# A change to a kernel

A Trainium2 kernel in raw Bass. Each change is traced through the code before it is run; then its result is given, and at the end why.

## The reference

~~~python
import numpy as np
import jax
import jax.numpy as jnp
def _softmax(x, axis=-1):
    return jax.nn.softmax(x, axis=axis)
def _gelu(x):
    return jax.nn.gelu(x, approximate=True)
def _silu(x):
    return jax.nn.silu(x)
def _sigmoid(x):
    return jax.nn.sigmoid(x)
def _layernorm(x, axis=-1, eps=1e-5):
    m = jnp.mean(x, axis=axis, keepdims=True)
    v = jnp.var(x, axis=axis, keepdims=True)
    return (x - m) / jnp.sqrt(v + eps)
def _scatter_add(tgt, idx, src, axis=0):
    return tgt.at[idx].add(src)
def _segment_sum(src, seg, n):
    return jax.ops.segment_sum(src, seg, n)
kernel_name = 'mk_conv_seq_d1_conv_nhwc256_f00ea6'
def setup_inputs(seed: int = 0):
    np.random.seed(seed)
    _w = jnp.asarray
    def _rec_inputs():
        import jax
        import jax.numpy as jnp
        _gk = jax.random.key(seed)
        x = -0.0003929 + 0.9999 * jax.random.normal(jax.random.fold_in(_gk, 1), (16, 64, 64, 256), jnp.float32)
        return x
    x = _rec_inputs()
    def _L0_conv_setup():
        import jax, jax.numpy as jnp
        import numpy as np
        NUM_HEADS = 8
        KERNEL = 3
        def _arsinh_norm(x, w, b):
            return w * jnp.arcsinh(x) + b
        def _nbr_idx(L, k):
            start = jnp.clip(jnp.arange(L) - k // 2, 0, L - k)
            return start[:, None] + jnp.arange(k)
        def _na2d(x, qkv_w, qkv_b, proj_w, proj_b, num_heads=NUM_HEADS, k=KERNEL):
            B, H, W, C = x.shape
            hd = C // num_heads
            qkv = x @ qkv_w + qkv_b
            q, kk, v = jnp.split(qkv, 3, axis=-1)
            q = q.reshape(B, H, W, num_heads, hd) * hd ** (-0.5)
            kk = kk.reshape(B, H, W, num_heads, hd)
            v = v.reshape(B, H, W, num_heads, hd)
            ri = _nbr_idx(H, k)[:, None, :, None]
            ci = _nbr_idx(W, k)[None, :, None, :]
            nb_k = kk[:, ri, ci].reshape(B, H, W, k * k, num_heads, hd)
            nb_v = v[:, ri, ci].reshape(B, H, W, k * k, num_heads, hd)
            scores = jnp.einsum('bijnd,bijmnd->bijnm', q, nb_k)
            attn = jax.nn.softmax(scores, axis=-1)
            out = jnp.einsum('bijnm,bijmnd->bijnd', attn, nb_v).reshape(B, H, W, C)
            return out @ proj_w + proj_b
        key = jax.random.key(seed)
        ks = jax.random.split(key, 8)
        B, H, W, C = (16, 64, 64, 256)
        s = 0.02
        return {'h': jax.random.normal(ks[0], (B, H, W, C), dtype=jnp.float32), 'qkv_w': jax.random.normal(ks[1], (C, 3 * C), dtype=jnp.float32) * s, 'qkv_b': jnp.zeros((3 * C,), jnp.float32), 'proj_w': jax.random.normal(ks[2], (C, C), dtype=jnp.float32) * s, 'proj_b': jnp.zeros((C,), jnp.float32), 'n1_w': jnp.ones((C,), jnp.float32), 'n1_b': jnp.zeros((C,), jnp.float32), 'n2_w': jnp.ones((C,), jnp.float32), 'n2_b': jnp.zeros((C,), jnp.float32), 'mlp_w1': jax.random.normal(ks[3], (C, 2 * C), dtype=jnp.float32) * s, 'mlp_b1': jnp.zeros((2 * C,), jnp.float32), 'mlp_w2': jax.random.normal(ks[4], (2 * C, C), dtype=jnp.float32) * s, 'mlp_b2': jnp.zeros((C,), jnp.float32)}
    _L0_conv_all = _L0_conv_setup()
    _L0_conv_in = {k: v for k, v in _L0_conv_all.items() if k in ('qkv_w', 'qkv_b', 'proj_w', 'proj_b', 'n1_w', 'n1_b', 'n2_w', 'n2_b', 'mlp_w1', 'mlp_b1', 'mlp_w2', 'mlp_b2', )}
    del _L0_conv_all
    return {
        "x": x,
        "L0_conv_qkv_w": _L0_conv_in["qkv_w"],
        "L0_conv_qkv_b": _L0_conv_in["qkv_b"],
        "L0_conv_proj_w": _L0_conv_in["proj_w"],
        "L0_conv_proj_b": _L0_conv_in["proj_b"],
        "L0_conv_n1_w": _L0_conv_in["n1_w"],
        "L0_conv_n1_b": _L0_conv_in["n1_b"],
        "L0_conv_n2_w": _L0_conv_in["n2_w"],
        "L0_conv_n2_b": _L0_conv_in["n2_b"],
        "L0_conv_mlp_w1": _L0_conv_in["mlp_w1"],
        "L0_conv_mlp_b1": _L0_conv_in["mlp_b1"],
        "L0_conv_mlp_w2": _L0_conv_in["mlp_w2"],
        "L0_conv_mlp_b2": _L0_conv_in["mlp_b2"],
    }
def reference(x, L0_conv_qkv_w, L0_conv_qkv_b, L0_conv_proj_w, L0_conv_proj_b, L0_conv_n1_w, L0_conv_n1_b, L0_conv_n2_w, L0_conv_n2_b, L0_conv_mlp_w1, L0_conv_mlp_b1, L0_conv_mlp_w2, L0_conv_mlp_b2):
    import jax
    import jax.numpy as jnp
    def _L0_conv_ref(h, qkv_w, qkv_b, proj_w, proj_b, n1_w, n1_b, n2_w, n2_b, mlp_w1, mlp_b1, mlp_w2, mlp_b2):
        import jax, jax.numpy as jnp
        import numpy as np
        NUM_HEADS = 8
        KERNEL = 3
        def _arsinh_norm(x, w, b):
            return w * jnp.arcsinh(x) + b
        def _nbr_idx(L, k):
            start = jnp.clip(jnp.arange(L) - k // 2, 0, L - k)
            return start[:, None] + jnp.arange(k)
        def _na2d(x, qkv_w, qkv_b, proj_w, proj_b, num_heads=NUM_HEADS, k=KERNEL):
            B, H, W, C = x.shape
            hd = C // num_heads
            qkv = x @ qkv_w + qkv_b
            q, kk, v = jnp.split(qkv, 3, axis=-1)
            q = q.reshape(B, H, W, num_heads, hd) * hd ** (-0.5)
            kk = kk.reshape(B, H, W, num_heads, hd)
            v = v.reshape(B, H, W, num_heads, hd)
            ri = _nbr_idx(H, k)[:, None, :, None]
            ci = _nbr_idx(W, k)[None, :, None, :]
            nb_k = kk[:, ri, ci].reshape(B, H, W, k * k, num_heads, hd)
            nb_v = v[:, ri, ci].reshape(B, H, W, k * k, num_heads, hd)
            scores = jnp.einsum('bijnd,bijmnd->bijnm', q, nb_k)
            attn = jax.nn.softmax(scores, axis=-1)
            out = jnp.einsum('bijnm,bijmnd->bijnd', attn, nb_v).reshape(B, H, W, C)
            return out @ proj_w + proj_b
        h1 = _arsinh_norm(h, n1_w, n1_b)
        h = h + _na2d(h1, qkv_w, qkv_b, proj_w, proj_b)
        h2 = _arsinh_norm(h, n2_w, n2_b)
        ff = jax.nn.gelu(h2 @ mlp_w1 + mlp_b1, approximate=False) @ mlp_w2 + mlp_b2
        return h + ff
    def _gn(v, G=32, eps=1e-5):
        B_, H_, W_, C_ = v.shape
        g = v.reshape(B_, H_, W_, G, C_ // G)
        m = jnp.mean(g, axis=(1, 2, 4), keepdims=True)
        s = jnp.var(g, axis=(1, 2, 4), keepdims=True)
        return ((g - m) / jnp.sqrt(s + eps)).reshape(v.shape)
    def _ln_c(v, eps=1e-6):
        m = jnp.mean(v, axis=-1, keepdims=True)
        s = jnp.var(v, axis=-1, keepdims=True)
        return (v - m) / jnp.sqrt(s + eps)
    def _ln_t(v, eps=1e-5):
        m = jnp.mean(v, axis=-1, keepdims=True)
        s = jnp.var(v, axis=-1, keepdims=True)
        return (v - m) / jnp.sqrt(s + eps)
    def _to_tokens(v):
        B_, H_, W_, C_ = v.shape
        return v.reshape(B_, H_ * W_, C_)
    def _from_tokens(t, like):
        return t.reshape(like.shape)
    x = _L0_conv_ref(x, L0_conv_qkv_w, L0_conv_qkv_b, L0_conv_proj_w, L0_conv_proj_b, L0_conv_n1_w, L0_conv_n1_b, L0_conv_n2_w, L0_conv_n2_b, L0_conv_mlp_w1, L0_conv_mlp_b1, L0_conv_mlp_w2, L0_conv_mlp_b2)
    return x
_drawn_inputs = setup_inputs
def setup_inputs(seed=0):
    import zlib
    import numpy as np
    out = dict(_drawn_inputs(seed))
    spreads = {'L0_conv_qkv_b': (0.0, 0.1),
     'L0_conv_proj_b': (0.0, 0.1),
     'L0_conv_n1_w': (1.0, 0.6),
     'L0_conv_n1_b': (0.0, 0.779),
     'L0_conv_n2_w': (1.0, 0.6),
     'L0_conv_n2_b': (0.0, 0.8),
     'L0_conv_mlp_b1': (0.0, 0.351),
     'L0_conv_mlp_b2': (0.0, 0.1)}
    factors = {}
    for name, (base, spread) in spreads.items():
        noise = np.random.default_rng([zlib.crc32(name.encode()), seed]).standard_normal(out[name].shape)
        drawn = base * np.exp(spread * noise) if base else spread * noise
        out[name] = jnp.asarray(drawn.astype(out[name].dtype))
    for name, factor in factors.items():
        out[name] = (out[name] * factor).astype(out[name].dtype)
    return out
~~~

## The kernel

This version passes the check below. Parts that the changes do not touch are left out, as marked.

~~~python
from contextlib import ExitStack
import numpy as np
import concourse.bass as bass
from concourse import mybir
ALU = mybir.AluOpType
# ... lines 6 to 11 stand in the diff
IMAGES, SIDE, C = 16, 64, 256
HEADS = 8
HD = C // HEADS
HID = 2 * C
G = C // P
HPG = HEADS // G
PAIRS = HEADS // 2
TS = 8
WIN = TS + 2
NK = WIN * WIN
NQ = TS * TS
TILES = SIDE // TS
SLOTS = TILES // 2
BPI = SIDE // TS
BANDS = IMAGES * BPI
TOK = TS * SIDE
BLOCKS = TOK // P
PITCH = SIDE + 2
HALF = TOK // 2
VW = 2 * HD + 1
VROW = PAIRS * VW
# ... lines 33 to 42 stand in the diff
SIGN, MAGNITUDE = 0x80000000, 0x7FFFFFFF
# ... lines 44 to 51 stand in the diff
SETUP_QK, SETUP_V, SETUP_1, SETUP_P = 3, 4, 6, 7
MAXT_COLS = slice(PAIRS * NK, PAIRS * NK + P // 2)
MAX_COLS = slice(PAIRS * NK + P // 2, PAIRS * NK + P // 2 + HEADS)
# ... lines 55 to 57 left out
Q_BANK = [2, 0]
X_BANK = [1, 0]
# ... lines 60 to 74 stand in the diff
            first = min(max(TS * b + q - 1, 0), SIDE - 3)
            for r in range(WIN):
                if not first <= TS * b - 1 + r < first + 3:
                    query[b, r, :, :, q, :] = MASKED_Q
    for c in range(TILES):
        for q in range(TS):
            first = min(max(TS * c + q - 1, 0), SIDE - 3)
            for r in range(WIN):
                if not first <= TS * c - 1 + r < first + 3:
# ... lines 84 to 92 stand in the diff
          ident_c, ident16_c, key_marks_c, key_max_c, query_mask_c, out):
    x_rows = x.rearrange("i r j c -> (i r j) c")
    out_rows = out.rearrange("i r j c -> (i r j) c")
    v_rows = nc.dram_tensor("v_rows", (V_ROWS, 2 * VROW), F16).ap()
    with ExitStack() as ctx:
        def sb(name, shape, dt):
            return ctx.enter_context(nc.sbuf_tensor(name, shape, dt))
        def sem(name):
# ... lines 101 to 107 stand in the diff
        w2_hi, w2_lo = sb("w2_hi", [P, MT, C], F16), sb("w2_lo", [P, MT, C], F16)
        n1w, n1b = sb("n1w", [P, G], F32), sb("n1b", [P, G], F32)
        n2w, n2b = sb("n2w", [P, G], F32), sb("n2b", [P, G], F32)
        bv_in, bv = sb("bv_in", [P, 2], F32), sb("bv", [P, 2], F32)
        b1_in, b1 = sb("b1_in", [P, MT], F32), sb("b1", [P, MT], F32)
        bqk_in, bqk = sb("bqk_in", [P, 2 * G], F32), sb("bqk", [P, 2 * G], F32)
        bp_in, bp = sb("bp_in", [P, G], F32), sb("bp", [P, G], F32)
        b2 = sb("b2", [P, C], F32)
        xin = sb("xin", [P, BLOCKS, C], F32)
        xT = [sb(f"xT{i}", [P, G, TOK], F32) for i in range(XT)]
        a_hi, a_lo = sb("a_hi", [P, G, TOK], F16), sb("a_lo", [P, G, TOK], F16)
        k_nat = sb("k_nat", [P, 2, G, TS, PITCH], F16)
# ... lines 120 to 133 stand in the diff
        o_lo = [sb(f"o_lo{i}", [P, 2, TOK], F16) for i in range(2)]
        ln1_s, ln1_u = sb("ln1_s", [P, G * TOK], F32), sb("ln1_u", [P, G * TOK], F32)
        ln2_s, ln2_u = sb("ln2_s", [P, G * TOK], F32), sb("ln2_u", [P, G * TOK], F32)
        h = [sb(f"h{i}", [P, G, TOK], F32) for i in range(2)]
        b_hi, b_lo = sb("b_hi", [P, G, TOK], F16), sb("b_lo", [P, G, TOK], F16)
        g32 = sb("g32", [P, MT, TOK], F32)
        g_hi, g_lo = sb("g_hi", [P, MT, TOK], F16), sb("g_lo", [P, MT, TOK], F16)
        y = [sb(f"y{i}", [P, 2, C], F32) for i in range(2)]
        stage = keys[:].rearrange("p i k -> p (i k)").bitcast(F32)
        W_AT = {"qkv": (0, G, 3 * C), "proj": (G * 3 * C, 2, C), "w1": (G * 3 * C + 2 * C, G, HID),
                "w2": (G * 3 * C + 2 * C + G * HID, MT, C)}
        W_END = G * 3 * C + 2 * C + G * HID + MT * C
        def staged(name):
            at, n, m = W_AT[name]
            return stage[:, at:at + n * m]
        def staged3(name):
            at, n, m = W_AT[name]
            return staged(name).rearrange("p (n m) -> p n m", m=m)
        wqkv, wproj, w1, w2 = (staged3(n) for n in ("qkv", "proj", "w1", "w2"))
        wscaled = stage[:, W_END:W_END + G * 3 * C]
# ... lines 154 to 160 stand in the diff
        pe_x, pe_q, pe_k, pe_v, pe_proj, pe_m1, pe_m2 = (
            sem("pe_" + s) for s in ("x", "q", "k", "v", "proj", "m1", "m2"))
        pe_s, pe_max, pe_st, pe_av, pe_ot = (sem("pe_" + s) for s in ("s", "max", "st", "av", "ot"))
        xT_ready, h_ready, abs1, abs2, sum1, sum2 = (sem("dve_" + s) for s in ("xT", "h", "abs1", "abs2", "sum1", "sum2"))
        asinh1, asinh2, y_ready = (sem("dve_" + s) for s in ("asinh1", "asinh2", "y"))
        q_lo_ready, k_lo_ready, v_lo_ready, o_lo_ready = (sem("dve_" + s) for s in ("q_lo", "k_lo", "v_lo", "o_lo"))
        max32_ready, max_hi_ready, max_ready, maxrow_ready = (
            sem("dve_" + s) for s in ("max32", "max_hi", "max", "maxrow"))
        recip_ready, norm_ready = sem("dve_recip"), sem("dve_norm")
        sq1, ln1a, root1, log1, sq2, ln2a, root2, log2 = (
            sem("act_" + s) for s in ("sq1", "ln1a", "root1", "log1", "sq2", "ln2a", "root2", "log2"))
        q_hi_ready, k_hi_ready, v_hi_ready, o_hi_ready, gelu_ready, prob_ready, p_hi_ready = (
            sem("act_" + s) for s in ("q_hi", "k_hi", "v_hi", "o_hi", "gelu", "prob", "p_hi"))
        a_hi_ready, a_lo_ready, b_hi_ready, b_lo_ready, g_hi_ready, g_lo_ready, p_lo_ready = (
            sem("pool_" + s) for s in ("a_hi", "a_lo", "b_hi", "b_lo", "g_hi", "g_lo", "p_lo"))
        win_main = sem("act_win_main")
        win_bottom, win_top = sem("pool_win_bottom"), sem("pool_win_top")
        block = ctx.enter_context(nc.Block())
        def flat2(t):
            return t[:].rearrange("p g n -> p (g n)")
# ... lines 181 to 187 stand in the diff
            return ps[:, TURN_BANK[half], :].rearrange("p (c e q) -> p c e q", e=2, q=NQ)
        def key_window(par, head, c):
# ... lines 190 to 196 stand in the diff
            return max(t * per + n, 0) if isinstance(t, int) else t * per + n
        def landed(band, dmas):
            return (band // 2) * (16 * dmas) + 16 * dmas if has(band) else 0
        def run(step, first):
            for t in range(first, BANDS + 2):
                step(t, t % XT)
# ... lines 203 to 209 stand in the diff
                (n1w[:], n1_w.rearrange("(g p) -> p g", p=P)), (n1b[:], n1_b.rearrange("(g p) -> p g", p=P)),
                (n2w[:], n2_w.rearrange("(g p) -> p g", p=P)), (n2b[:], n2_b.rearrange("(g p) -> p g", p=P)),
# ... lines 212 to 216 left out
            wp = proj_w.rearrange("(p e d) n -> p d e n", p=PAIRS, e=2)
            bvp = qkv_b[2 * C:3 * C].rearrange("(p e d) -> p d e", p=PAIRS, e=2)
            for p in range(PAIRS):
                loads.append((wproj[HD * p:HD * p + HD], wp[p]))
                loads.append((bv_in[HD * p:HD * p + HD], bvp[p]))
            assert len(loads) == N_LOADS
            def load_x(t):
                sp.dma_start(xin[:], x_rows[bass.ds(t * TOK, TOK)].rearrange("(k p) c -> p k c", p=P)).then_inc(x_in, 16)
            sp.dma_start(ident[:], ident_c).then_inc(ident_in, 16)
            load_x(0)
            for to, of in loads:
# ... lines 228 to 250 stand in the diff
            def store_v(t):
                sp.wait_ge(v_lo_ready, signals(t, 2, 2))
                rows = v_rows[bass.ds(t * TOK + PAD_ROWS, TOK)]
# ... lines 254 to 262 stand in the diff
            def store_y(t, n):
                sp.wait_ge(y_ready, signals(t, 2, n + 1))
                dst = out_rows[bass.ds(t * TOK + n * 2 * P, 2 * P)]
# ... lines 266 to 272 stand in the diff
            for par in range(2):
# ... lines 274 to 317 stand in the diff
            for n in range(2):
                sp.wait_ge(y_out[n], 16 * BANDS)
        @block.tensor
        def _(pe):
            def mm(o, a, b, start=False, stop=False):
                return pe.matmul(o, a, b, start=start, stop=stop, skip_group_check=True)
            def three(o, a_parts, b_parts, start, stop):
                (ah, al), (bh, bl) = a_parts, b_parts
                mm(o, ah, bh, start=start)
                mm(o, ah, bl)
                return mm(o, al, bh, stop=stop)
            def x_transposes(t, g):
# ... lines 330 to 335 left out
                else:
                    pe.wait_ge(q_lo_ready, signals(t - 1, G, 2))
# ... lines 338 to 371 left out
            def v_product(t, n):
                if n == 0:
                    pe.wait_ge(q_lo_ready, signals(t, G, 1))
# ... lines 375 to 436 left out
            def mlp_out(t, par, n):
# ... lines 438 to 445 left out
                elif has(t + 4):
                    pe.wait_ge(q_lo_ready, signals(t + 4, G, 2))
                elif has(t + 1):
                    pe.wait_ge(h_ready, signals(t + 1, G, 1))
                for k in range(2):
                    tok = slice((2 * n + k) * P, (2 * n + k + 1) * P)
                    o = ps[:, OUT_BANK[n], k * C:(k + 1) * C]
# ... lines 453 to 459 left out
            def scores(t, par, k):
                pe.wait_ge(maxrow_ready, signals(t, SLOTS, k))
                if k == 0:
                    pe.wait_ge(q_in[par], landed(t, Q_DMAS))
                    pe.wait_ge(k_in[par], landed(t, K_DMAS))
                for n in range(2):
# ... lines 466 to 489 stand in the diff
                    pe.wait_ge(v_in[par], landed(t, TILES))
                pe.wait_ge(norm_ready, signals(t, TILES, c))
                pe.wait_ge(p_lo_ready, signals(t, TILES, c + 1))
                b = c % 2
                for p in range(PAIRS):
                    o = ps[:, B_AV, p * VW:(p + 1) * VW]
                    ph, pl = (q[b][0:NK, p * P:(p + 1) * P] for q in (p_hi, p_lo))
                    s = three(o, (ph, pl), (v_win[par][:, c, 0, p, :], v_win[par][:, c, 1, p, :]), p == 0, True)
                s.then_inc(pe_av, 1)
            def setup():
                pe.wait_ge(w_in, 16 * N_LOADS)
                for n in range(2 * G):
                    for g in range(G):
                        mm(ps[:, SETUP_QK, n:n + 1], wqkv[:, g, n * P:(n + 1) * P], n1b[:, g:g + 1],
# ... lines 504 to 522 left out
            def opening(t):
# ... lines 524 to 526 left out
                elif t == -1:
                    pe.wait_ge(v_lo_ready, signals(0, 2, 2))
                    pe.wait_ge(q_lo_ready, signals(0, G, 2))
# ... lines 530 to 533 left out
                if t > -3:
# ... lines 535 to 543 left out
                    q_matmuls(1)
                    pe.wait_ge(q_lo_ready, signals(t + 2, G, 1))
# ... lines 546 to 552 stand in the diff
                    scores_t(0, 0, 1)
            def step(t, u):
                par = u % 2
                att, pre, post, fin, fill = has(t), has(t + 2), has(t - 1), has(t - 2), has(t + 3)
# ... lines 557 to 571 stand in the diff
                        q_product(t + 2, 1)
                    if k == 2 and fin:
                        mlp_out(t - 2, par, 0)
# ... lines 575 to 584 stand in the diff
                    if k == 1 and fill:
                        x_transposes(t + 3, 0)
                    if k == 1 and pre:
# ... lines 588 to 590 left out
                    if k == 1 and pre:
# ... lines 592 to 594 left out
                    if k == 2 and att:
# ... lines 596 to 609 left out
        def _(v):
            def zero(ap, value=0.0):
                v.memset(ap, value).then_inc(zeroed, 1)
# ... lines 613 to 626 left out
            def setup():
                v.wait_ge(w_in, 16 * N_LOADS)
# ... lines 629 to 649 left out
                v.memset(keys[:, :, HEADS * TILES * NK:KROW], 0.0).then_inc(keys_zeroed, 1)
            def x_from_transposes(t, u, g):
                v.wait_ge(pe_x, signals(t, G, g + 1))
                v.tensor_scalar(xT[u][:, g, :], ps[:, X_BANK[g], :], WS, None, ALU.mult).then_inc(xT_ready, 1)
            def magnitude(out, of, s):
                v.tensor_single_scalar(out.bitcast(U32), of.bitcast(U32), MAGNITUDE, ALU.bitwise_and).then_inc(s, 1)
            def magnitude_plus_root(u, root, s):
                v.scalar_tensor_tensor(out=u, in0=u, scalar=INV, in1=root, op0=ALU.mult, op1=ALU.add).then_inc(s, 1)
# ... lines 658 to 687 left out
            def q_low(t, par, g):
                v.wait_ge(q_hi_ready, signals(t, G, g + 1))
                v.scalar_tensor_tensor(
                    out=q_nat[par][:, 1, g].rearrange("p c q -> p (c q)"), in0=ps[:, Q_BANK[g], :], scalar=bqk[:, g:g + 1],
                    in1=q_nat[par][:, 0, g].rearrange("p c q -> p (c q)"),
                    op0=ALU.add, op1=ALU.subtract).then_inc(q_lo_ready, 1)
            def k_low(t, g):
                v.wait_ge(k_hi_ready, signals(t, G, g + 1))
                v.scalar_tensor_tensor(
                    out=k_nat[:, 1, g, :, 1:1 + SIDE], in0=rows_of(ps[:, K_BANK[g], :]), scalar=bqk[:, G + g:G + g + 1],
                    in1=k_nat[:, 0, g, :, 1:1 + SIDE], op0=ALU.add, op1=ALU.subtract).then_inc(k_lo_ready, 1)
            def v_low(t, n):
                v.wait_ge(v_hi_ready, signals(t, 2, n + 1))
                part = slice(2 * PAIRS * n, 2 * PAIRS * (n + 1))
                v.scalar_tensor_tensor(
                    out=v_nat[:, 1, part, 0:2 * HD], in0=ps[:, V_BANK[n], :].rearrange("p (a d) -> p a d", d=2 * HD),
                    scalar=INV, in1=v_nat[:, 0, part, 0:2 * HD], op0=ALU.mult, op1=ALU.subtract).then_inc(v_lo_ready, 1)
            def o_low(t, par, half):
                v.wait_ge(o_hi_ready, signals(t, 2, half + 1))
                v.tensor_tensor(turned(o_lo[par], half), turn_bank(half), turned(o_hi[par], half),
                                ALU.subtract).then_inc(o_lo_ready, 1)
            def result(t, n):
                v.wait_ge(pe_m2, signals(t, 2, n + 1))
                v.wait_ge(y_out[n], signals(t, 16, 0))
                v.scalar_tensor_tensor(out=y[n][:], in0=ps[:, OUT_BANK[n], :].rearrange("p (k c) -> p k c", c=C), scalar=INV,
                                       in1=b2[:].rearrange("p (a c) -> p a c", a=1).to_broadcast([P, 2, C]),
                                       op0=ALU.mult, op1=ALU.add).then_inc(y_ready, 1)
            def maximum(t, k):
                v.wait_ge(pe_s, signals(t, SLOTS, k + 1))
                v.tensor_reduce(maxima_of_pair(),
                                ps[:, B_S:B_S + 2, 0:PAIRS * NK].rearrange("p n (a k) -> p n a k", k=NK),
# ... lines 719 to 734 stand in the diff
                v.reciprocal(recip[c % 2][:], av[:, :, 2 * HD:VW]).then_inc(recip_ready, 1)
            def normalise(t, c):
                av = ps[:, B_AV, 0:VROW].rearrange("p (a w) -> p a w", w=VW)
                v.wait_ge(recip_ready, signals(t, TILES, c + 1))
                v.wait_ge(pe_ot, signals(t - 1, 2, c // (TILES // 2) + 1))
                for e in range(2):
                    r = slice(NQ * e, NQ * e + NQ)
                    s = v.tensor_tensor(o_norm[r, c], av[r, :, HD * e:HD * e + HD],
                                        recip[c % 2][r].to_broadcast([NQ, PAIRS, HD]), ALU.mult)
# ... lines 744 to 773 left out
            def step(t, u):
                par, old = u % 2, 1 - u % 2
                att, pre, post, fin, fill = has(t), has(t + 2), has(t - 1), has(t - 2), has(t + 3)
                for k in range(SLOTS):
                    ta, ka = (t, k + 1) if k + 1 < SLOTS else (t + 1, 0)
                    more = has(ta)
                    if more:
                        maximum(ta, ka)
                        maximum_high(ta, ka)
                        maximum_low(ta, ka)
                    if k == 0 and post:
                        o_low(t - 1, old, 1)
                    if k == 0 and pre:
                        k_low(t + 2, 0)
                    if k == 1 and pre:
# ... lines 789 to 792 left out
                        magnitude1(t + 3, (u + 3) % XT)
                    if k == 3 and att:
# ... lines 795 to 805 stand in the diff
                        h_from_projection(t - 1, old, (u - 1) % XT, 0)
                        h_from_projection(t - 1, old, (u - 1) % XT, 1)
                    if k == 1 and pre:
# ... lines 809 to 814 left out
                    if k == 1 and pre:
# ... lines 816 to 820 left out
                    if att:
# ... lines 822 to 825 left out
                    if k == 1 and pre:
                        v_low(t + 2, 1)
# ... lines 828 to 836 stand in the diff
        @block.scalar
        def _(act):
            log_exp_set, gelu_set = "natural_log_exp_and_others", "gelu_and_others"
            act.preload_act_table_set(log_exp_set)
            def square(s, of, sq):
                act.activation(s, of, ACT.Square, scale=INV).then_inc(sq, 1)
# ... lines 843 to 862 left out
            def q_high(t, par, g):
                act.wait_ge(pe_q, signals(t, G, g + 1))
                if g == 0:
                    act.wait_ge(q_in[par], landed(t - 2, Q_DMAS))
                act.activation(q_nat[par][:, 0, g].rearrange("p c q -> p (c q)"), ps[:, Q_BANK[g], :],
                               ACT.Identity, bias=bqk[:, g:g + 1]).then_inc(q_hi_ready, 1)
            def k_high(t, g):
                act.wait_ge(pe_k, signals(t, G, g + 1))
                if g == 0:
                    act.wait_ge(win_main, signals(t - 1, 1, 1))
# ... lines 873 to 875 left out
            def windows_main(t, par, lo):
# ... lines 877 to 881 left out
                for g in range(G):
                    a = k_nat[:, lo, g]
                    rows = bass.AP(a.tensor, a.offset, [list(a.ap[0]), [TS, TILES], [PITCH, TS], [1, WIN]])
                    to = k_win[par][:, lo, g].rearrange("p c (r j) -> p c r j", j=WIN)
                    s = act.activation(to[:, :, 1:1 + TS], rows, ACT.Copy)
                if lo == 1:
                    s.then_inc(win_main, 1)
            def v_high(t, n):
                act.wait_ge(pe_v, signals(t, 2, n + 1))
                if n == 0:
                    act.wait_ge(v_out, signals(t, 16 * V_DMAS, 0))
                part = slice(2 * PAIRS * n, 2 * PAIRS * (n + 1))
# ... lines 894 to 900 left out
            def probabilities(t, c):
                b = c % 2
                act.wait_ge(pe_st, signals(t, TILES, c + 1))
                act.wait_ge(p_lo_ready, signals(t, TILES, c - 1))
                act.activation(prob[b][0:NK], ps[0:NK, B_ST + b, :], ACT.Exp, scale=INV * INV).then_inc(prob_ready, 1)
                act.activation(p_hi[b][0:NK], ps[0:NK, B_ST + b, :], ACT.Exp, scale=INV * INV).then_inc(p_hi_ready, 1)
# ... lines 907 to 914 left out
            def opening(t):
# ... lines 916 to 920 left out
                else:
                    if t == -2:
                        act.wait_ge(zeroed, N_ZERO)
# ... lines 924 to 933 left out
            def step(t, u):
                par, old = u % 2, 1 - u % 2
                att, pre, post, fill = has(t), has(t + 2), has(t - 1), has(t + 3)
# ... lines 937 to 975 left out
        def _(pool):
            def p_low(t, c):
                pool.wait_ge(p_hi_ready, signals(t, TILES, c + 1))
                pool.wait_ge(pe_av, signals(t, TILES, c - 1))
                b = c % 2
                pool.tensor_tensor(p_lo[b][0:NK], prob[b][0:NK], p_hi[b][0:NK], ALU.subtract).then_inc(p_lo_ready, 1)
            def a_parts(t):
                pool.wait_ge(asinh1, signals(t, 1, 1))
                pool.wait_ge(pe_v, signals(t - 1, 2, 2))
                for g in range(G):
                    pool.tensor_copy(a_hi[:, g, :], ln1_u[:, g * TOK:(g + 1) * TOK]).then_inc(a_hi_ready, 1)
                    pool.wait_ge(a_hi_ready, signals(t, G, g + 1))
                    pool.tensor_tensor(a_lo[:, g, :], ln1_u[:, g * TOK:(g + 1) * TOK], a_hi[:, g, :],
                                       ALU.subtract).then_inc(a_lo_ready, 1)
            def b_parts(t):
                pool.wait_ge(asinh2, signals(t, 1, 1))
                pool.wait_ge(pe_m1, signals(t - 1, MT, MT))
                for g in range(G):
                    pool.tensor_copy(b_hi[:, g, :], ln2_u[:, g * TOK:(g + 1) * TOK]).then_inc(b_hi_ready, 1)
                    pool.wait_ge(b_hi_ready, signals(t, G, g + 1))
                    pool.tensor_tensor(b_lo[:, g, :], ln2_u[:, g * TOK:(g + 1) * TOK], b_hi[:, g, :],
                                       ALU.subtract).then_inc(b_lo_ready, 1)
            def g_parts(t, ms):
                pool.wait_ge(gelu_ready, signals(t, MT, ms[-1] + 1))
                pool.wait_ge(pe_m2, signals(t - 1, 2, 2))
                for m in ms:
                    pool.tensor_copy(g_hi[:, m, :], g32[:, m, :]).then_inc(g_hi_ready, 1)
                    pool.wait_ge(g_hi_ready, signals(t, MT, m + 1))
                    pool.tensor_tensor(g_lo[:, m, :], g32[:, m, :], g_hi[:, m, :], ALU.subtract).then_inc(g_lo_ready, 1)
# ... lines 1005 to 1009 left out
            def windows_bottom(t, par):
# ... lines 1011 to 1014 left out
                s.then_inc(win_bottom, 1)
# ... lines 1016 to 1021 left out
            def step(t, u):
                par, old = u % 2, 1 - u % 2
                att, pre, post, fin, fill = has(t), has(t + 2), has(t - 1), has(t - 2), has(t + 3)
# ... lines 1025 to 1041 left out
            pool.wait_ge(zeroed, N_ZERO)
# ... lines 1043 to 1057 left out
~~~

## The check

Each version is built for the chip and then run in the instruction-level simulator with its race detector on. The run must end, and the outputs must be finite and agree with the reference within bounds. A version can fail by a data race, a semaphore race, a deadlock, NaN or inf, wrong values, a read of memory that it has not written, or a refusal by the build. The simulator fills memory that was never written with NaN and refuses most reads of bytes that still belong to an earlier tile.

## Change 1, to the kernel above

~~~diff
--- before.py
+++ after.py
@@ -6,6 +6,7 @@
 ACT = mybir.ActivationFunctionType
 F32 = mybir.dt.float32
 F16 = mybir.dt.float16
+BF16 = mybir.dt.bfloat16
 U32 = mybir.dt.uint32
 AX = mybir.AxisListType
 P = 128
@@ -33,10 +34,8 @@
 MT = HID // P
 WS = 16.0
 INV = 1.0 / WS
+M0 = 32
 MASK0 = 3 * HD
-MAX0 = MASK0 + 2 * WIN
-MAX_ROWS = 2 * PAIRS
-MAX_SCALE = 2.0 ** -15
 KPAD = P - NK
 KROW = HEADS * TILES * NK + KPAD
 MASKED_Q, MASKED_K = -32768.0, 32768.0
@@ -44,8 +43,8 @@
 PAD_ROWS = SIDE + 1
 V_ROWS = PAD_ROWS + IMAGES * SIDE * SIDE + PAD_ROWS
 XT = 4
-N_LOADS = 12 + 2 * PAIRS
-N_ZERO = 9
+N_LOADS = 13 + 2 * PAIRS
+N_ZERO = 11
 V_BV, V_ALL = 8, 23
 Q_DMAS, K_DMAS, V_DMAS = 3 * HPG + 1, 3 * HPG, 2
 B_S, B_ST, B_AV = 3, 5, 7
@@ -60,15 +59,18 @@
 V_BANK = [2, 1]
 OUT_BANK = [2, 0]
 IN_BANK = [2, 0, 1, 2]
+def bfloat16_bits(a):
+    return (np.ascontiguousarray(a, np.float32).view(np.uint32) >> 16).astype(np.uint16)
 def constants():
     ident = np.eye(P, dtype=np.float32)
     marks = np.zeros((2 * WIN, WIN, WIN), np.float16)
     for r in range(WIN):
         marks[r, r, :] = MASKED_K
         marks[WIN + r, :, r] = MASKED_K
-    key_max = np.zeros((2, PAIRS, PAIRS, 2, TILES * NK), np.float16)
-    for p in range(PAIRS):
-        key_max[:, p, p] = -1.0 / MAX_SCALE
+    key_max = np.zeros((P, 2, PAIRS, P), np.float32)
+    for n in range(2):
+        for p in range(PAIRS):
+            key_max[[M0 + PAIRS * n + p, M0 + HEADS + PAIRS * n + p], n, p, :NK] = -1.0
     query = np.zeros((BPI, 2 * WIN, HEADS, TILES, TS, TS), np.float16)
     for b in range(BPI):
         for q in range(TS):
@@ -84,9 +86,9 @@
                     query[:, WIN + r, :, c, :, q] = MASKED_Q
     return {
         "ident": ident,
-        "ident16": np.eye(P, dtype=np.float16),
+        "ident16": bfloat16_bits(np.eye(P)),
         "key_marks": marks.reshape(2 * WIN, NK),
-        "key_max": key_max.reshape(MAX_ROWS, HEADS * TILES * NK),
+        "key_max": bfloat16_bits(key_max.reshape(P, 2 * PAIRS * P)),
         "query_mask": query.reshape(BPI, 2 * WIN, HEADS * TILES * NQ),
     }
 def build(nc, x, qkv_w, qkv_b, proj_w, proj_b, n1_w, n1_b, n2_w, n2_b, mlp_w1, mlp_b1, mlp_w2, mlp_b2,
@@ -101,7 +103,8 @@
             return ctx.enter_context(nc.semaphore(name))
         ps = ctx.enter_context(nc.psum_tensor("ps", [P, 8, 512], F32))
         ident = sb("ident", [P, P], F32)
-        ident16 = sb("ident16", [P, P], F16)
+        ident16 = sb("ident16", [P, P], BF16)
+        key_max = sb("key_max", [P, 2 * PAIRS, P], BF16)
         wqkv_hi, wqkv_lo = sb("wqkv_hi", [P, G, 3 * C], F16), sb("wqkv_lo", [P, G, 3 * C], F16)
         wproj_hi, wproj_lo = sb("wproj_hi", [P, 2, C], F16), sb("wproj_lo", [P, 2, C], F16)
         w1_hi, w1_lo = sb("w1_hi", [P, G, HID], F16), sb("w1_lo", [P, G, HID], F16)
@@ -120,14 +123,14 @@
         k_win = [sb(f"k_win{i}", [P, 2, G, TILES, NK], F16) for i in range(2)]
         keys = sb("keys", [P, 2, KROW], F16)
         q_nat = [sb(f"q_nat{i}", [P, 2, G, TILES, NQ], F16) for i in range(2)]
-        queries = [sb(f"queries{i}", [P, G, HPG, TILES, NQ], F16) for i in range(2)]
+        queries = [sb(f"queries{i}", [P, HPG, G, TILES, NQ], F16) for i in range(2)]
         v_nat = sb("v_nat", [P, 2, BLOCKS * PAIRS, VW], F16)
         v_win = [sb(f"v_win{i}", [NK, TILES, 2, PAIRS, VW], F16) for i in range(2)]
         prob = [sb(f"prob{i}", [P, 512], F32) for i in range(2)]
         p_hi = [sb(f"p_hi{i}", [P, 512], F16) for i in range(2)]
         p_lo = [sb(f"p_lo{i}", [P, 512], F16) for i in range(2)]
-        maxima = [sb(f"maxima{i}", [P, 2, P], F16) for i in range(2)]
-        max_row = [sb(f"max_row{i}", [MAX_ROWS, 2, 2 * NQ], F16) for i in range(2)]
+        maxima = [sb(f"maxima{i}", [P, P], BF16) for i in range(2)]
+        max_row = [sb(f"max_row{i}", [P, P], BF16) for i in range(2)]
         recip = [sb(f"recip{i}", [P, PAIRS, 1], F32) for i in range(2)]
         o_norm = sb("o_norm", [P, TILES, PAIRS, HD], F32)
         o_hi = [sb(f"o_hi{i}", [P, 2, TOK], F16) for i in range(2)]
@@ -154,7 +157,6 @@
         ident_in, w_in, pads_in, marks_in, x_in, v_out = sem("ident_in"), sem("w_in"), sem("pads_in"), sem("marks_in"), sem("x_in"), sem("v_out")
         q_in = [sem("q_in0"), sem("q_in1")]
         k_in = [sem("k_in0"), sem("k_in1")]
-        max_in = sem("max_in")
         v_in = [sem("v_in0"), sem("v_in1")]
         y_out = [sem("y_out0"), sem("y_out1")]
         zeroed, setup_v, setup_pe, keys_zeroed = sem("zeroed"), sem("setup_v"), sem("setup_pe"), sem("keys_zeroed")
@@ -181,7 +183,7 @@
         def rows_of(ap):
             return ap.rearrange("p (i j) -> p i j", j=SIDE)
         def maxima_of_pair():
-            return ps[:, B_S, MAX_COLS].rearrange("p (n a) -> p n a", n=2)
+            return ps[:, B_S, MAX_COLS]
         def turned(o, half):
             return o[:, :, half * HALF:(half + 1) * HALF].rearrange("p e (c q) -> p c e q", q=NQ)
         def turn_bank(half):
@@ -190,7 +192,7 @@
             at = (head * TILES + c) * NK
             return keys[:, par, at:at + P]
         def query_tile(par, head, c):
-            return queries[par][:, head // HPG, head % HPG, c, :]
+            return queries[par][:, head % HPG, head // HPG, c, :]
         def has(band):
             return not isinstance(band, int) or 0 <= band < BANDS
         def signals(t, per, n):
@@ -203,7 +205,8 @@
         @block.sync
         def _(sp):
             loads = [
-                (ident16[:], ident16_c),
+                (ident16[:], ident16_c.bitcast(BF16)),
+                (key_max[:].rearrange("p a k -> p (a k)"), key_max_c.bitcast(BF16)),
                 (wqkv, qkv_w.rearrange("(g p) n -> p g n", p=P)),
                 (w1, mlp_w1.rearrange("(g p) n -> p g n", p=P)),
                 (w2, mlp_w2.rearrange("(m p) n -> p m n", p=P)),
@@ -228,23 +231,22 @@
                 sp.dma_start(to, of, allow_slow_non_contiguous=True).then_inc(w_in, 16)
             sp.wait_ge(pe_x, signals(0, G, G))
             load_x(1)
-            def place_queries(t, par, n):
+            def place_queries(t, par, b):
+                sp.wait_ge(q_lo_ready, signals(t, G, G))
+                sp.wait_ge(pe_st, signals(t - 2, TILES, TILES))
                 for part, lo in enumerate((0, 0, 1)):
-                    sp.dma_start(queries[par][HD * part:HD * part + HD, :, n].rearrange("d g c q -> d g (c q)"),
-                                 q_nat[par][HD * n:HD * n + HD, lo].rearrange("d g c q -> d g (c q)")
-                                 ).then_inc(q_in[par], 16)
-            def place_query_masks(par, b):
-                sp.dma_start(queries[par][MASK0:MASK0 + 2 * WIN].rearrange("k g n c q -> k (g n c q)"),
+                    for n in range(HPG):
+                        sp.dma_start(queries[par][HD * part:HD * part + HD, n].rearrange("d g c q -> d (g c q)"),
+                                     q_nat[par][HD * n:HD * n + HD, lo].rearrange("d g c q -> d (g c q)")
+                                     ).then_inc(q_in[par], 16)
+                sp.dma_start(queries[par][MASK0:MASK0 + 2 * WIN].rearrange("k n g c q -> k (n g c q)"),
                              query_mask_c[b]).then_inc(q_in[par], 16)
-            def place_maxima(t, par, k):
-                sp.wait_ge(maxrow_ready, signals(t, SLOTS, k + 1))
-                for e in range(2):
-                    to = queries[par][MAX0:MAX0 + MAX_ROWS].rearrange("r g (m e) c q -> r e (g m) (c q)", e=2)
-                    of = max_row[k % 2][0:MAX_ROWS, e].rearrange("r (a z) -> r a z", a=1).to_broadcast([MAX_ROWS, PAIRS, 2 * NQ])
-                    sp.dma_start(to[:, e, :, 2 * k * NQ:(2 * k + 2) * NQ], of).then_inc(max_in, 16)
-            def place_keys(t, par, ns):
-                for n in ns:
-                    for part, lo in enumerate((0, 1, 0)):
+            def place_keys(t, par):
+                sp.wait_ge(win_main, signals(t, 1, 1))
+                if has(t + 1):
+                    sp.wait_ge(win_bottom, signals(t, 1, 1))
+                for part, lo in enumerate((0, 1, 0)):
+                    for n in range(HPG):
                         to = keys[HD * part:HD * part + HD, par, 0:HEADS * TILES * NK].rearrange("d (g n k) -> d g n k", g=G, n=HPG)
                         sp.dma_start(to[:, :, n], k_win[par][HD * n:HD * n + HD, lo].rearrange("d g c k -> d g (c k)")
                                      ).then_inc(k_in[par], 16)
@@ -254,9 +256,11 @@
                 for lo in range(2):
                     sp.dma_start(rows[:, lo * VROW:(lo + 1) * VROW].rearrange("(k p) w -> p k w", p=P),
                                  v_nat[:, lo].rearrange("p (k a) w -> p k (a w)", a=PAIRS)).then_inc(v_out, 16)
-            def gather_v(t, par, cs):
+            def gather_v(t, par):
+                sp.wait_ge(pe_av, signals(t - 2, TILES, TILES))
+                sp.wait_ge(v_out, signals(t + 1, 16 * V_DMAS, 16 * V_DMAS if has(t + 1) else 0))
                 rows = v_rows[bass.ds(t * TOK, 2 * PAD_ROWS + TOK)]
-                for c in cs:
+                for c in range(TILES):
                     window = bass.AP(rows.tensor, rows.offset + c * TS * 2 * VROW,
                                      [[SIDE * 2 * VROW, WIN], [2 * VROW, WIN], [1, 2 * VROW]])
                     sp.dma_start(v_win[par][:, c].rearrange("k l a w -> k (l a w)"), window).then_inc(v_in[par], 16)
@@ -266,7 +270,7 @@
                 sp.dma_start(dst.rearrange("(k p) c -> p k c", p=P), y[n][:]).then_inc(y_out[n], 16)
             sp.wait_ge(zeroed, N_ZERO)
             for at in (0, V_ROWS - PAD_ROWS):
-                sp.dma_start(v_rows[at:at + PAD_ROWS], queries[0][0:PAD_ROWS].rearrange("p g n c q -> p (g n c q)")[:, 0:2 * VROW]
+                sp.dma_start(v_rows[at:at + PAD_ROWS], queries[0][0:PAD_ROWS].rearrange("p n g c q -> p (n g c q)")[:, 0:2 * VROW]
                              ).then_inc(pads_in, 16)
             sp.wait_ge(pads_in, 32)
             sp.wait_ge(keys_zeroed, 1)
@@ -274,44 +278,20 @@
                 windows = keys[MASK0:MASK0 + 2 * WIN, par, 0:HEADS * TILES * NK].rearrange("p (n k) -> p n k", k=NK)
                 marks = bass.AP(key_marks_c.tensor, key_marks_c.offset, [[NK, 2 * WIN], [0, HEADS * TILES], [1, NK]])
                 sp.dma_start(windows, marks).then_inc(marks_in, 16)
-                sp.dma_start(keys[MAX0:MAX0 + MAX_ROWS, par, 0:HEADS * TILES * NK], key_max_c).then_inc(marks_in, 16)
             def step(t, u):
                 par = u % 2
-                att, soon = has(t), has(t + 1)
-                if soon:
-                    sp.wait_ge(q_lo_ready, signals(t + 1, G, G))
-                    sp.wait_ge(pe_st, signals(t - 1, TILES, TILES))
-                    place_queries(t + 1, 1 - par, 0)
-                    place_queries(t + 1, 1 - par, 1)
-                if att:
-                    place_maxima(t, par, 1)
-                if soon:
-                    place_queries(t + 1, 1 - par, 2)
-                    place_queries(t + 1, 1 - par, 3)
-                    place_query_masks(1 - par, (t + 1) % BPI)
-                    sp.wait_ge(win_main, signals(t + 1, 1, 1))
-                    if has(t + 2):
-                        sp.wait_ge(win_bottom, signals(t + 1, 1, 1))
-                    place_keys(t + 1, 1 - par, (0,))
-                if att:
-                    place_maxima(t, par, 2)
-                if soon:
-                    place_keys(t + 1, 1 - par, (1, 2, 3))
+                if has(t + 1):
+                    place_queries(t + 1, 1 - par, (t + 1) % BPI)
+                    place_keys(t + 1, 1 - par)
                 if has(t + 4):
                     sp.wait_ge(pe_x, signals(t + 3, G, G))
                     load_x(t + 4)
                 if has(t + 2):
                     store_v(t + 2)
-                if att:
-                    place_maxima(t, par, 3)
                 if has(t - 2):
                     store_y(t - 2, 0)
-                if soon:
-                    sp.wait_ge(pe_av, signals(t - 1, TILES, TILES))
-                    sp.wait_ge(v_out, signals(t + 2, 16 * V_DMAS, 16 * V_DMAS if has(t + 2) else 0))
-                    gather_v(t + 1, 1 - par, range(0, TILES // 2))
-                    place_maxima(t + 1, 1 - par, 0)
-                    gather_v(t + 1, 1 - par, range(TILES // 2, TILES))
+                if has(t + 1):
+                    gather_v(t + 1, 1 - par)
                 if has(t - 2):
                     store_y(t - 2, 1)
             run(step, -2)
@@ -466,24 +446,26 @@
                     c = 2 * k + n
                     for p in range(PAIRS):
                         for e in range(2):
-                            s = mm(ps[NQ * e:NQ * e + NQ, B_S + n, p * NK:(p + 1) * NK], query_tile(par, 2 * p + e, c)[0:MAX0],
-                                   key_window(par, 2 * p + e, c)[0:MAX0, 0:NK], start=(p == 0), stop=True)
+                            s = mm(ps[NQ * e:NQ * e + NQ, B_S + n, p * NK:(p + 1) * NK], query_tile(par, 2 * p + e, c),
+                                   key_window(par, 2 * p + e, c)[:, 0:NK], start=(p == 0), stop=True)
                 s.then_inc(pe_s, 1)
             def max_rows(t, k):
                 pe.wait_ge(max_ready, signals(t, SLOTS, k + 1))
-                for n in range(2):
-                    s = pe.transpose(ps[:, B_S + n, MAXT_COLS].bitcast(F16), maxima[k % 2][:, n], ident16[:])
-                s.then_inc(pe_max, 1)
+                pe.transpose(ps[:, B_S, MAXT_COLS].bitcast(BF16), maxima[k % 2][:], ident16[:]).then_inc(pe_max, 1)
             def scores_t(t, par, c):
-                if c % 2 == 0:
-                    pe.wait_ge(max_in, signals(t, 32 * SLOTS, 32 * (c // 2 + 1)))
                 pe.wait_ge(p_hi_ready, signals(t, TILES, c - 1))
-                r = slice(0, MAX0 + MAX_ROWS)
                 for p in range(PAIRS):
                     for e in range(2):
                         at = (2 * p + e) * NQ
-                        s = mm(ps[:, B_ST + c % 2, at:at + NQ], key_window(par, 2 * p + e, c)[r],
-                               query_tile(par, 2 * p + e, c)[r], start=(p == 0 and e == 0), stop=True)
+                        mm(ps[:, B_ST + c % 2, at:at + NQ], key_window(par, 2 * p + e, c),
+                           query_tile(par, 2 * p + e, c), start=(p == 0 and e == 0))
+            def subtract_max(t, c):
+                k = c // 2
+                if c % 2 == 0:
+                    pe.wait_ge(maxrow_ready, signals(t, SLOTS, k + 1))
+                for p in range(PAIRS):
+                    s = mm(ps[:, B_ST + c % 2, p * P:(p + 1) * P], key_max[:, (c % 2) * PAIRS + p, :], max_row[k % 2][:],
+                           stop=True)
                 s.then_inc(pe_st, 1)
             def weighted(t, par, c):
                 if c == 0:
@@ -546,7 +528,7 @@
                     v_matmuls(0)
                     v_matmuls(1)
                 if t == -1:
-                    pe.wait_ge(marks_in, 64)
+                    pe.wait_ge(marks_in, 32)
                     scores(0, 0, 0)
                     max_rows(0, 0)
                     scores_t(0, 0, 0)
@@ -557,15 +539,15 @@
                 for k in range(SLOTS):
                     ahead = (t, par, k + 1) if k + 1 < SLOTS else (t + 1, 1 - par, 0)
                     more = has(ahead[0])
+                    if att:
+                        subtract_max(t, 2 * k)
+                        subtract_max(t, 2 * k + 1)
                     if more:
                         scores(*ahead)
                     if k == 0 and post:
                         turn(t - 1, 1)
                     if k == 0 and pre:
                         k_product(t + 2, 0)
-                    if k == 0 and more:
-                        max_rows(ahead[0], ahead[2])
-                    if k == 0 and pre:
                         k_product(t + 2, 1)
                     if k == 1 and pre:
                         q_product(t + 2, 0)
@@ -575,10 +557,10 @@
                     if k == 3 and post:
                         mlp_in(t - 1, 0)
                         mlp_in(t - 1, 1)
-                    if k > 0 and more:
-                        max_rows(ahead[0], ahead[2])
                     if att:
                         weighted(t, par, 2 * k)
+                    if more:
+                        max_rows(ahead[0], ahead[2])
                     if k == 0 and post:
                         projection(t - 1, 1 - par, 0)
                         projection(t - 1, 1 - par, 1)
@@ -719,16 +701,16 @@
                                 AX.X, ALU.max).then_inc(max32_ready, 1)
             def maximum_high(t, k):
                 v.wait_ge(max32_ready, signals(t, SLOTS, k + 1))
-                v.tensor_scalar(maxima[k % 2][:, :, 0:PAIRS], maxima_of_pair(), MAX_SCALE, None, ALU.mult).then_inc(max_hi_ready, 1)
+                v.tensor_copy(maxima[k % 2][:, M0:M0 + HEADS], maxima_of_pair()).then_inc(max_hi_ready, 1)
             def maximum_low(t, k):
                 v.wait_ge(max_hi_ready, signals(t, SLOTS, k + 1))
                 b = k % 2
-                v.scalar_tensor_tensor(out=maxima[b][:, :, PAIRS:2 * PAIRS], in0=maxima_of_pair(), scalar=MAX_SCALE,
-                                       in1=maxima[b][:, :, 0:PAIRS], op0=ALU.mult, op1=ALU.subtract).then_inc(max_ready, 1)
+                v.tensor_tensor(maxima[b][:, M0 + HEADS:M0 + 2 * HEADS], maxima_of_pair(), maxima[b][:, M0:M0 + HEADS],
+                                ALU.subtract).then_inc(max_ready, 1)
             def maxima_to_rows(t, k):
                 v.wait_ge(pe_max, signals(t, SLOTS, k + 1))
-                rows = ps[0:MAX_ROWS, B_S:B_S + 2, MAXT_COLS].bitcast(F16).rearrange("r n (e q) -> r e n q", q=NQ)
-                v.tensor_copy(max_row[k % 2][:].rearrange("r e (n q) -> r e n q", q=NQ), rows).then_inc(maxrow_ready, 1)
+                r = slice(M0, M0 + 2 * HEADS)
+                v.tensor_copy(max_row[k % 2][r, :], ps[r, B_S, MAXT_COLS].bitcast(BF16)).then_inc(maxrow_ready, 1)
             def sum_reciprocal(t, c):
                 v.wait_ge(pe_av, signals(t, TILES, c + 1))
                 av = ps[:, B_AV, 0:VROW].rearrange("p (a w) -> p a w", w=VW)
@@ -795,11 +777,11 @@
                         o_low(t, par, 0)
                     if k == 3 and fill:
                         sign1(t + 3, (u + 3) % XT)
-                    if more:
-                        maxima_to_rows(ta, ka)
                     if att:
                         sum_reciprocal(t, 2 * k)
                         normalise(t, 2 * k)
+                    if more:
+                        maxima_to_rows(ta, ka)
                     if k == 0 and pre:
                         k_low(t + 2, 1)
                     if k == 0 and post:
@@ -828,9 +810,9 @@
                     if k == 2 and fin:
                         result(t - 2, 1)
             for t_ in queries:
-                zero(t_[:].rearrange("p g n c q -> p (g n c q)").bitcast(U32), 0)
-            for t_ in maxima:
-                zero(t_[:].rearrange("p n k -> p (n k)"))
+                zero(t_[:].rearrange("p n g c q -> p (n g c q)").bitcast(U32), 0)
+            for t_ in (*maxima, *max_row):
+                zero(t_[:])
             for t in range(-3, 0):
                 opening(t)
             run(step, 0)
~~~

### Trace

1. The hunks in order.
 - `BF16` is added. `MAX0`, `MAX_ROWS`, `MAX_SCALE` go and `M0 = 32` comes. `N_LOADS` goes 12 to 13 (+8), `N_ZERO` 9 to 11.
 - `constants` now gives `key_max` as [128, 8·128] bf16 bits, and `ident16` as bf16 bits.
 - SBUF: `key_max` is new, `queries` becomes [P, HPG, G, TILES, NQ], and `maxima` and `max_row` become [P, P] bf16. Semaphore `max_in` is gone.
 - `maxima_of_pair` is flat, 8 columns of bank `B_S`. `query_tile` is re-indexed.
 - Sync queue: `place_maxima` and the DMA that wrote `keys[MAX0:MAX0 + MAX_ROWS, ...]` are removed. Placement helpers are regrouped.
 - PE: `scores` and `scores_t` drop their row slices. There is one transpose per slot. `subtract_max` is new and carries `pe_st`. `marks_in` goes 64 to 32.
 - `max_rows` moves behind `weighted(t, par, 2 * k)`. On VectorE the high/low split is bf16, and `maxima_to_rows` moves behind `normalise`.
 - The zeroing loop covers `(*maxima, *max_row)`.

2. Counts. One load is added, so 13 + 8 = 21 matches the assert, and PE setup waits `16 * N_LOADS` before `key_max` or `ident16` is read. Zeroing adds two `max_row` tiles: 9 + 2 = 11. Marks are now one DMA per parity: 2·16 = 32. Query DMAs are 3·4 + 1 = 13 = `Q_DMAS`, and key DMAs are 12 = `K_DMAS`.

3. Layout of `queries`. `place_queries` writes `queries[...][rows, n]` as (g c q) from `q_nat` partitions 32n..32n+31. `query_tile` reads `head % HPG, head // HPG`, so head = g·4 + n agrees. The mask is identical for every head, so its (n g) order gives the same values.

4. Does `subtract_max` select the right rows? `maximum_high` fills columns 32..39 (n·4 + a) and `maximum_low` fills 40..47. After the transpose these are partitions 32..47, with columns e·64 + q. `key_max` has -1 at 32 + 4n + p and 40 + 4n + p in columns below 100. The output columns p·128 + e·64 + q equal `(2 * p + e) * NQ`. The transpose output takes 64 fp32 columns, 400..463, and the maxima sit in 464..471. VectorE reads start at partition 32 and both operands share a quadrant. The flat [P, 8] reduce output has the 2·4 elements of the reduced input. Any shape check in the builder is not shown, and the Trainium skill does not say.

5. Accumulation in bank `B_ST + c % 2`. `scores_t` sets start only for p = e = 0, which clears the bank's bits. The other seven matmuls find clear bits and overwrite their own columns. `subtract_max` has no start and adds. The Trainium skill's PSUM page describes this: without `first_mm` the write adds where the bit is set. Tile c + 2 enters the bank only after `p_hi_ready` reaches c + 1, and that follows `pe_st` of tile c. The calls of `scores_t` inside the slot loop are left out.

6. Reuse of `max_row[k % 2]`. `maxima_to_rows` for k + 2 waits for `pe_max` of k + 2, and that transpose is issued after `subtract_max` of k on PE. Matmuls complete in program order on that engine, so the read is over. For `maxima[k % 2]`, `maximum_high` of k + 2 follows `pe_s` of k + 2, later than the transpose of k. The next `scores` waits `maxrow_ready` before it writes `B_S`.

7. Could the new order lock? In slot k the PE runs subtract(2k), subtract(2k+1), scores(k+1), weighted(2k), max_rows(k+1). VectorE runs maximum(k+1), reciprocal(2k), normalise(2k), rows(k+1). Reciprocal needs `pe_av` from weighted(2k), which comes before max_rows. Weighted(2k) needs `p_lo` of 2k, which comes from subtract(2k). At k = 3 the next slot is (t+1, 0). At the last band `more` is false and both queues skip it. No printed cycle appears.

8. Removed waits. `place_queries(t)` keeps `pe_st` of band t - 2, now raised after both score forms of that band. `place_keys` follows it on the same queue, so old readers of `keys[par]` are finished. `gather_v` keeps its `pe_av` and `v_out` waits.

9. Space. `key_max` adds 2048 bytes per partition. `maxima` and `max_row` each give back 512. Net growth is 1024 against roughly 203,600 used of about 212,800. This fits.

10. Which contraction rows do the score matmuls read now? The operands are `query_tile(par, ...)` and `key_window(par, ...)` with all 128 partitions. Before, `scores` stopped at `[0:MAX0]` = 116 rows, and `scores_t` stopped at 116 + 8 = 124. Rows 116..127 are therefore new to `scores`, and 116..127 have changed source for `scores_t`.
 - In `queries`, rows 0..95 come from three parts of 32, and 96..115 from the masks. Rows 116..127 stay zero from `zero(t_[:]...)`.
 - In `keys`, rows 0..95 come from `place_keys`, and 96..115 from the marks DMA. Rows 116..123 were written by the DMA of `key_max_c`, which is removed. Rows 124..127 had no printed writer and no reader.

11. What do `keys` rows 116..127 hold? `stage = keys[:]...bitcast(F32)` lays fp32 weights over all partitions. `W_END` = 1536 + 512 + 1024 + 1024 = 4096, and `wscaled` adds 1536. That is 5632 fp32 words, or fp16 elements 0..11263. Parity 0 occupies 0..6427, wholly inside. The only printed clearing is `v.memset(keys[:, :, HEADS * TILES * NK:KROW], 0.0)`, columns 6400..6427. So row 116, parity 0, columns 0..6399 still hold the bits of `wqkv`, `wproj`, `w1` and part of `w2`, now read as fp16.

12. Does a zero query row hide this? The low half of an fp32 weight is an arbitrary 16-bit pattern. About one in 32 has all five fp16 exponent bits set, meaning Inf or NaN. With 12 rows and 100 keys per window, some are certain. Zero times Inf or NaN is NaN. Parity 1 covers elements 6428..12855, so those from 11264 on have no printed writer in these rows and start as NaN.

13. Could a left-out line clear them? Setup lines 629 to 649 are left out, so a partition-wise memset of `keys` there cannot be excluded. The printed lines show only the tail clear. The earlier slice `slice(0, MAX0 + MAX_ROWS)` also stopped short of rows 124..127.

14. First meeting point: `scores(0, 0, 0)` in `opening(-1)`. A sum over these 128 rows is NaN. `scores_t` contracts the same rows into `B_ST`, on which Exp, `prob` and the output depend. On the printed lines this occurs on every schedule. The new subtraction, its counts and its ordering hold. The forecast is NaN from the uncleared key rows, with the unseen setup lines as the main doubt.

Verdict before the run: it produces NaN or inf (chance of passing: 36 in 100).

### Result

The version produced NaN or inf.

~~~text
NonfiniteError: keys has 25 nan elements, 0.1953125%
~~~

## Trying a fix

Steps 10 to 14 found this fault. In the message, 25 NaN elements at 0.1953125% make 12,800 elements: one 128-row, 100-column window of `keys`, as `scores` reads it. The rows need finite contents; clearing `keys` before the marks DMA serves both score forms and both parities.

~~~diff
--- before.py
+++ after.py
@@ -630,5 +630,5 @@
                 link(v.tensor_scalar(bp[:], bp[:], WS, None, ALU.mult))
                 assert count[0] == V_ALL, count[0]
-                v.memset(keys[:, :, HEADS * TILES * NK:KROW], 0.0).then_inc(keys_zeroed, 1)
+                v.memset(keys[:], 0.0).then_inc(keys_zeroed, 1)
             def x_from_transposes(t, u, g):
                 v.wait_ge(pe_x, signals(t, G, g + 1))
~~~

Rows 116 to 127 become zero in both parities, and the marks and key DMAs still overwrite their rows after `keys_zeroed`, whose count stays 1. The wider clear destroys staged weights, so every reader must be finished; the marks DMA already needed that, likely through left-out setup waits before this memset. Space is unchanged. Left-out `scores_t` calls and the unproven flat reduce output remain the main risks, and they weigh less than the evidence for this cure. Chance of passing: 80 in 100.

The patched version passed the check.

The run confirms that stale contents of `keys` were the fault and that clearing all of it before the marks DMA suffices; the patched version was not run on a chip. The patch cures the fault and gives up no part of the change, at the price of a wider memset. Its safety for the last readers of the staged weights rested on left-out setup lines. Bounding the rows in `scores` and `scores_t` would also serve.

## Why change 1 failed

The deciding rule comes from the code and floating-point arithmetic: every contracted row needs finite data in both operands, and the zero rows of `queries` do not cancel NaN.

Before the change, `[0:MAX0]` kept `scores` to rows 0..115. `scores_t` stopped below row 124, and the DMA of `key_max_c` filled rows 116..123 over the staged weights. A chip would hold the same leftover weight bits, so NaN scores are expected there.

The trace in hindsight. The forecast was right. Steps 10 to 12 decided it.

Step 12 is false in one range: "those from 11264 on have no printed writer in these rows". The tail memset also covers parity 1, elements 12828..12855, so of the elements from 11264 on only 11264..12827 have no printed writer. The first scores read parity 0 and do not need that range.

Step 10 is wrong on rows 124..127. It says they "had no printed writer", but the staged weight loads and the tail memset write them, as step 11 implies. It also says they had "no reader", while the printed setup matmuls read `wqkv[:, g, n * P:(n + 1) * P]` over all 128 partitions of the staging view; only the score matmuls did not read them. And it gives them a "changed source" for `scores_t`, which did not read them before.

Step 13 left a doubt about left-out setup lines. The first result settles it: no unseen line made the rows finite. The accumulation, counts and slot order of steps 2 to 8 stand unchanged in the patched version, which passed.

To carry over. When a change widens a matmul's contraction slice or removes the DMA that filled some of its rows, list the last writer of every partition now contracted, including any aliased staging view. Zero rows in the other operand do not make leftover NaN bits harmless.
